# Cross-attention with column-normalised softmax, projection, ReLU and residual over 32 batches

A Trainium2 kernel in Tile, and a series of changes to it. Each change is traced through the code, then its result is given.

For each of 32 batches the kernel forms keys and projected values from `x`, then walks the 1024 query rows in eight blocks of 128: scores on the tensor engine, a row softmax on the scalar and vector engines, and a product with the values that accumulates in `pair(2)` and `pair(3)`. Operands are split into three `F32R` forms, `HIGH`, `LOW` and `REST`, whose three products add up to the full product. The row blocks are also summed into `acc`, whose column sums plus `EPS` give the divisor, with its reciprocal in `rc`. All eight PSUM banks are one tile, and SBUF tiles share slots by tag, with one slot for `z`, `xe`, `xf` and `acc`, three for `ef` and four for `raw`. The `InOrder` wrappers keep each compute engine's calls in code order, and tracked dependencies order the engines and transfers among themselves.

## The reference

~~~python
import numpy as np
import jax
import jax.numpy as jnp
def _softmax(x, axis=-1):
    return jax.nn.softmax(x, axis=axis)
def _gelu(x):
    return jax.nn.gelu(x, approximate=True)
def _silu(x):
    return jax.nn.silu(x)
def _sigmoid(x):
    return jax.nn.sigmoid(x)
def _layernorm(x, axis=-1, eps=1e-05):
    m = jnp.mean(x, axis=axis, keepdims=True)
    v = jnp.var(x, axis=axis, keepdims=True)
    return (x - m) / jnp.sqrt(v + eps)
def _scatter_add(tgt, idx, src, axis=0):
    return tgt.at[idx].add(src)
def _segment_sum(src, seg, n):
    return jax.ops.segment_sum(src, seg, n)
kernel_name = 'mk_xattn_seq_d1_seqx_r2_879c67'
def setup_inputs(seed: int=0):
    np.random.seed(seed)
    _w = jnp.asarray
    def _rec_inputs():
        import jax
        import jax.numpy as jnp
        _rk = jax.random.key(seed)
        x = 7.22e-05 + 1 * jax.random.normal(jax.random.fold_in(_rk, 1), (32, 256, 1024), jnp.float32)
        _lenS = 256 - jax.random.randint(jax.random.fold_in(_rk, 7), (32,), 0, max(1, 256 // 4) + 1, jnp.int32)
        _lenS2 = 256 - jax.random.randint(jax.random.fold_in(_rk, 8), (32,), 0, max(1, 256 // 4) + 1, jnp.int32)
        _ctx_2048P = jax.random.normal(jax.random.fold_in(_rk, 11), (32, 16, 1024), jnp.float32)
        _ctx_2048c = jax.random.dirichlet(jax.random.fold_in(_rk, 511), 0.3 * jnp.ones((16,), jnp.float32), (32, 256))
        _ctx_2048t = jnp.einsum('bsk,bkd->bsd', _ctx_2048c, _ctx_2048P)
        _ctx_2048t = _ctx_2048t * jax.lax.rsqrt(jnp.mean(jnp.square(_ctx_2048t)) + 1e-12) * 0.953939
        ctx_2048 = 4.13588e-05 + 0.999923 * (_ctx_2048t + 0.3 * jax.random.normal(jax.random.fold_in(_rk, 611), (32, 256, 1024), jnp.float32))
        return (x, ctx_2048)
    x, ctx_2048 = _rec_inputs()
    def _L0_xattn_setup():
        import jax, jax.numpy as jnp
        import numpy as np
        B, C, N = (8, 256, 1024)
        key = jax.random.key(seed)
        ks = jax.random.split(key, 7)
        s = 1.0 / np.sqrt(C)
        return {'x': jax.random.normal(ks[0], (B, C, N), dtype=jnp.float32), 'y': jax.random.normal(ks[1], (B, C, N), dtype=jnp.float32), 'w_qk': jax.random.normal(ks[2], (C, C), dtype=jnp.float32) * s, 'w_v': jax.random.normal(ks[3], (C, C), dtype=jnp.float32) * s, 'b_v': jax.random.normal(ks[4], (C,), dtype=jnp.float32) * s, 'w_t': jax.random.normal(ks[5], (C, C), dtype=jnp.float32) * s, 'b_t': jax.random.normal(ks[6], (C,), dtype=jnp.float32) * s}
    _L0_xattn_all = _L0_xattn_setup()
    _L0_xattn_in = {k: v for k, v in _L0_xattn_all.items() if k in ('w_qk', 'w_v', 'b_v', 'w_t', 'b_t')}
    del _L0_xattn_all
    return {'x': x, 'ctx_2048': ctx_2048, 'L0_xattn_w_qk': _L0_xattn_in['w_qk'], 'L0_xattn_w_v': _L0_xattn_in['w_v'], 'L0_xattn_b_v': _L0_xattn_in['b_v'], 'L0_xattn_w_t': _L0_xattn_in['w_t'], 'L0_xattn_b_t': _L0_xattn_in['b_t']}
def reference(x, ctx_2048, L0_xattn_w_qk, L0_xattn_w_v, L0_xattn_b_v, L0_xattn_w_t, L0_xattn_b_t):
    import jax
    import jax.numpy as jnp
    def _L0_xattn_ref(x, y, w_qk, w_v, b_v, w_t, b_t):
        import jax, jax.numpy as jnp
        import numpy as np
        B, C, N = (8, 256, 1024)
        x_q = jnp.einsum('oc,bcn->bno', w_qk, y)
        x_k = jnp.einsum('oc,bcn->bon', w_qk, x)
        x_v = jnp.einsum('oc,bcn->bon', w_v, x) + b_v[None, :, None]
        energy = jnp.einsum('bnc,bcm->bnm', x_q, x_k)
        attention = jax.nn.softmax(energy, axis=-1)
        attention = attention / (1e-07 + attention.sum(axis=1, keepdims=True))
        x_r = jnp.einsum('bcn,bnm->bcm', x_v, attention)
        x_r = jax.nn.relu(jnp.einsum('oc,bcn->bon', w_t, x - x_r) + b_t[None, :, None])
        return x + x_r
    x = _L0_xattn_ref(x, ctx_2048, L0_xattn_w_qk, L0_xattn_w_v, L0_xattn_b_v, L0_xattn_w_t, L0_xattn_b_t)
    return x
_drawn_inputs = setup_inputs
def setup_inputs(seed=0):
    import zlib
    import numpy as np
    out = dict(_drawn_inputs(seed))
    spreads = {}
    factors = {}
    for name, (base, spread) in spreads.items():
        noise = np.random.default_rng([zlib.crc32(name.encode()), seed]).standard_normal(out[name].shape)
        drawn = base * np.exp(spread * noise) if base else spread * noise
        out[name] = jnp.asarray(drawn.astype(out[name].dtype))
    for name, factor in factors.items():
        out[name] = (out[name] * factor).astype(out[name].dtype)
    return out
~~~

## The kernel

This version passes the check below.

~~~python
from contextlib import ExitStack, nullcontext
import concourse.bass as bass
import concourse.tile as tile
from concourse import mybir
from concourse.bass import ts
from concourse.masks import make_identity
from concourse._compat import with_exitstack
F32 = mybir.dt.float32
F32R = mybir.dt.float32r
AF = mybir.ActivationFunctionType
ALU = mybir.AluOpType
AX = mybir.AxisListType
@with_exitstack
def kernel_body(
    ctx: ExitStack,
    tc: tile.TileContext,
    x: bass.AP,
    y: bass.AP,
    w_qk: bass.AP,
    w_v: bass.AP,
    b_v: bass.AP,
    w_t: bass.AP,
    b_t: bass.AP,
    out: bass.AP,
):
    nc = tc.nc
    B, C, N = x.shape
    P = 128
    KC = C // P
    NT = N // P
    MB = 512
    MH = N // MB
    HT = NT // 2
    EPS = 1e-7
    G32 = 32
    NG = P // G32
    NB = N // G32
    UP = 4096.0
    FORMS = 3
    HIGH, LOW, REST = range(FORMS)
    ORDER = (HIGH, REST, LOW)
    const = ctx.enter_context(tc.tile_pool(name="const", bufs=1))
    ps_m = ctx.enter_context(tc.tile_pool(name="ps_m", bufs=1, space=bass.MemoryType.PSUM))
    one = ctx.enter_context(tc.tile_pool(name="one", bufs=1))
    yp = ctx.enter_context(tc.tile_pool(name="yp", bufs=3))
    ep = ctx.enter_context(tc.tile_pool(name="ep", bufs=3))
    rawp = ctx.enter_context(tc.tile_pool(name="rawp", bufs=4))
    sp = ctx.enter_context(tc.tile_pool(name="sp", bufs=4))
    class InOrder:
        def __init__(self, engine):
            self.engine = engine
            self.last = None
        def __getattr__(self, name):
            def call(*args, **kwargs):
                behind = nullcontext() if self.last is None else tc.issue_after(self.last.ins)
                with behind:
                    self.last = getattr(self.engine, name)(*args, **kwargs)
                return self.last
            return call
    pe, dve, act, pool = (InOrder(g) for g in (nc.tensor, nc.vector, nc.scalar, nc.gpsimd))
    load = nc.sync.dma_start
    banks = ps_m.tile([P, 8, MB], F32, name="banks")
    def pair(j):
        return banks[:, 2 * j : 2 * j + 2]
    def flat(p):
        return p.rearrange("p h m -> p (h m)")
    def value(v):
        return v.bitcast(F32)
    def accumulate(into, from_):
        return pool.dma_start(into, from_, accum_op=ALU.add)
    stage = one.tile([P, KC, N], F32, tag="z", name="stage")
    def two(j):
        return stage.rearrange("p k n -> p (k n)")[:, 2 * j * C : 2 * (j + 1) * C].rearrange(
            "p (k c) -> p k c", k=KC
        )
    wqk, wv, wt = two(0), two(1), two(2)
    ident = two(3)[:, 0, :P]
    bt = two(3)[:, 0, P : P + KC].rearrange("p (k o) -> p k o", o=1)
    bv = two(3)[:, 1]
    for k, start in enumerate((load, act.dma_start)):
        start(wqk[:, k], w_qk[ts(k, P)])
    def raw(name):
        return rawp.tile([P, N], F32, tag="raw", name=name)
    def raw_x(name, b, k, by=load):
        to = raw(f"{name}_{b}_{k}")
        by(to, x[b, ts(k, P)])
        return to
    def y_half(b, half):
        return y[b].rearrange("(k p) n -> p k n", p=P)[:, :, ts(half, MB)]
    x0 = [raw_x("x", 0, 0)]
    load(wt, w_t.rearrange("(k p) c -> p k c", p=P))
    load(wv, w_v.rearrange("(k p) c -> p k c", p=P))
    x0.append(raw_x("x", 0, 1))
    few = const.tile([P, P], F32, name="few")
    dve.memset(few, 0.0)
    parts = const.tile([P, NB, NG + 1], F32, name="parts")
    dve.memset(parts[:, :, NG], EPS)
    sc = const.tile([P, NB, 1], F32, name="sc")
    ubias = const.tile([P, KC, 1], F32, name="ubias")
    xbias = const.tile([P, KC, 1], F32, name="xbias")
    for _ in range(5):
        pe.matmul(banks[:, 7, :P], few, few, start=True, stop=True)
    make_identity(nc, ident)
    work = one.tile([P, 4, KC * C], F32, tag="xe", name="work")
    def area(j):
        return work[:, j].rearrange("p (k c) -> p k c", k=KC)
    class Weights:
        def __init__(self, name, p, by, d):
            self.forms = const.tile([P, FORMS, KC, C], F32R, name=name)
            self.p, self.by, self.d = p, by, d
            self.h, self.l, self.r = (self.forms[:, j] for j in range(FORMS))
        def high(self, at=slice(0, KC)):
            act.mul(self.h[:, at], self.p[:, at], self.by)
        def minus_high(self):
            dve.scalar_tensor_tensor(self.d, self.p, self.by, value(self.h), ALU.mult, ALU.subtract)
        def low(self):
            act.mul(self.l, self.d, UP)
        def rest(self):
            dve.scalar_tensor_tensor(self.r, self.p, self.by, value(self.l), ALU.mult, ALU.subtract)
    def matmul(into, lhs, rhs, start, stop):
        pe.matmul(into, lhs, rhs, start=start, stop=stop, skip_group_check=True)
    class Queries:
        def __init__(self, q):
            self.b, self.half = divmod(q, MH)
            self.from_ = raw(f"y_{self.b}_{self.half}").rearrange("p (k n) -> p k n", k=KC)
            load(self.from_, y_half(self.b, self.half))
        def high(self):
            self.f = yp.tile([P, FORMS, KC, MB], F32R, tag="yf", name=f"yf_{self.b}_{self.half}")
            act.copy(self.f[:, HIGH], self.from_)
        def minus(self):
            act.mul(self.f[:, REST], value(self.f[:, HIGH]), -1.0)
        def rest(self):
            accumulate(self.f[:, REST], y_half(self.b, self.half))
        def scaled(self):
            act.mul(self.f[:, LOW], value(self.f[:, HIGH]), 1.0 / UP)
        def low(self):
            accumulate(value(self.f[:, LOW]), value(self.f[:, REST]))
    class Right:
        def __init__(self, p, forms):
            self.p = flat(p)
            self.forms = forms
        def high(self):
            act.mul(self.forms[0], self.p, 1.0 / UP)
        def low(self):
            dve.scalar_tensor_tensor(
                self.forms[1], value(self.forms[0]), -UP, self.p, ALU.mult, ALU.add
            )
        def rest(self):
            dve.scalar_tensor_tensor(
                self.forms[2], self.p, 1.0 / UP, value(self.forms[1]), ALU.mult, ALU.subtract
            )
    class Batch:
        def __init__(self, b):
            self.b = b
            self.at = b % 2
            self.row, self.ef, self.uf = {}, {}, []
        def load_x(self):
            self.xr = [raw_x("x", self.b, k) for k in range(KC)]
        def x_high(self, k):
            if k == 0:
                self.xf = one.tile([P, FORMS, KC, N], F32R, tag="xf", name=f"xf_{self.b}")
            act.copy(self.xf[:, HIGH, k], self.xr[k])
        def x_rest(self, k):
            pool.tensor_tensor(
                self.xf[:, REST, k], self.xr[k], value(self.xf[:, HIGH, k]), ALU.subtract
            )
        def x_scaled(self, k):
            act.mul(self.xf[:, LOW, k], value(self.xf[:, HIGH, k]), 1.0 / UP)
        def x_low(self, k):
            accumulate(value(self.xf[:, LOW, k]), value(self.xf[:, REST, k]))
        def channels(self, p, w, i):
            for h in range(MH):
                for j in ORDER:
                    for k in range(KC):
                        matmul(
                            p[:, h],
                            w[:, j, k, ts(i, P)],
                            self.xf[:, j, k, ts(h, MB)],
                            j == ORDER[0] and k == 0,
                            j == ORDER[-1] and k == KC - 1,
                        )
        def keys(self, i):
            if i == 0:
                self.gf = one.tile([P, FORMS, KC, N], F32R, tag="gf", name=f"gf_{self.b}")
            p = pair((self.at + i) % 2)
            self.channels(p, gw.forms, i)
            return Right(p, [self.gf[:, j, i] for j in range(FORMS)])
        def first_keys(self, j, k):
            if not hasattr(self, "gf"):
                self.gf = one.tile([P, FORMS, KC, N], F32R, tag="gf", name=f"gf_{self.b}")
            for i in range(KC):
                for h in range(MH):
                    matmul(
                        pair(i)[:, h],
                        gw.forms[:, j, k, ts(i, P)],
                        self.xf[:, j, k, ts(h, MB)],
                        j == ORDER[0] and k == 0,
                        j == LOW and k == KC - 1,
                    )
            return [Right(pair(i), [self.gf[:, f, i] for f in range(FORMS)]) for i in range(KC)]
        def values(self, q):
            p = pair(2 if q else 3 if self.b == 0 else self.at)
            for t in range(HT):
                for j in ORDER:
                    for k in range(KC):
                        matmul(
                            p[:, t // 2, ts(t % 2, C)],
                            self.xf[:, j, k, ts(q * HT + t, P)],
                            vw.forms[:, j, k],
                            t % 2 == 0 and j == ORDER[0] and k == 0,
                            j == ORDER[-1] and k == KC - 1,
                        )
            u = one.tile([P, FORMS, HT * C], F32R, tag=f"uf{q}", name=f"uf_{self.b}_{q}")
            self.uf.append(u)
            return Right(p, [u[:, j] for j in range(FORMS)])
        def straight(self, c, to=3):
            self.channels(pair(to), tw, c)
            self.x_from = pair(to)
        def straight_out(self, c, halves=None):
            if not hasattr(self, "xe"):
                self.xe = one.tile([P, KC, N], F32, tag="xe", name=f"xe_{self.b}")
            at = slice(0, MH) if halves is None else halves
            act.activation(
                self.xe[:, c].rearrange("p (h m) -> p h m", h=MH)[:, at],
                self.x_from[:, at],
                AF.Identity,
                bias=xbias[:, c],
                scale=1.0,
            )
        def place(self, n):
            return pair((self.at + 1 + n) % 2)
        def energy(self, n, halves=range(MH)):
            p = self.place(n)
            yf = ys[self.b * MH + n // HT].f
            for h in halves:
                for j in ORDER:
                    for k in range(KC):
                        matmul(
                            p[:, h],
                            yf[:, j, k, ts(n % HT, P)],
                            self.gf[:, j, k, ts(h, MB)],
                            j == ORDER[0] and k == 0,
                            j == ORDER[-1] and k == KC - 1,
                        )
        def lowest(self, n):
            low = sp.tile([P, 1], F32, tag="nm", name=f"nm_{self.b}_{n}")
            dve.tensor_reduce(low, flat(self.place(n)), AX.X, ALU.min)
            self.row[n] = low
        def exp(self, n):
            rs = sp.tile([P, 1], F32, tag="rs", name=f"rs_{self.b}_{n}")
            p = flat(self.place(n))
            act.activation(p, p, AF.Exp, bias=self.row[n], scale=-1.0, accum_out=rs)
            self.row[n] = rs
        def recip(self, n):
            ri = sp.tile([P, 1], F32, tag="ri", name=f"ri_{self.b}_{n}")
            dve.reciprocal(ri, self.row[n])
            self.row[n] = ri
        def high(self, n, h):
            if n not in self.ef:
                self.ef[n] = ep.tile([P, FORMS, N], F32R, tag="ef", name=f"ef_{self.b}_{n}")
            act.mul(self.ef[n][:, HIGH, ts(h, MB)], self.place(n)[:, h], self.row[n])
        def rest(self, n, h):
            f = self.ef[n][:, :, ts(h, MB)]
            dve.scalar_tensor_tensor(
                f[:, REST], self.place(n)[:, h], self.row[n], value(f[:, HIGH]), ALU.mult, ALU.subtract
            )
        def scaled(self, n):
            act.mul(self.ef[n][:, LOW], value(self.ef[n][:, HIGH]), 1.0 / UP)
        def low(self, n):
            f = self.ef[n]
            pool.tensor_tensor(f[:, LOW], value(f[:, LOW]), value(f[:, REST]), ALU.add)
        def share(self, n, halves=range(MH)):
            p, ri = self.place(n), self.row[n]
            if n == 0:
                self.acc = one.tile([P, N], F32, tag="acc", name=f"acc_{self.b}")
            for h in halves:
                a = self.acc[:, ts(h, MB)]
                if n == 0:
                    dve.tensor_scalar(a, p[:, h], ri, None, ALU.mult)
                else:
                    dve.scalar_tensor_tensor(a, p[:, h], ri, a, ALU.mult, ALU.add)
        def forms(self, n):
            for h in range(MH):
                self.high(n, h)
                self.rest(n, h)
            self.scaled(n)
            self.low(n)
        def attention(self, n, parts=None):
            u = self.uf[n // HT][:, :, ts(n % HT, C)]
            for c, h in parts or [(c, h) for c in range(KC) for h in range(MH)]:
                for j in ORDER:
                    matmul(
                        pair(2 + c)[:, h],
                        u[:, j, ts(c, P)],
                        self.ef[n][:, j, ts(h, MB)],
                        n == 0 and j == ORDER[0],
                        n == NT - 1 and j == ORDER[-1],
                    )
        def columns(self):
            dve.tensor_reduce(
                parts[:, :, 0],
                self.acc.rearrange("p (j r) -> p j r", r=G32),
                AX.X,
                ALU.add,
                apply_transpose=True,
            )
        def inverse(self):
            def moved(out_, in_):
                dve.tensor_reduce(out_, in_.unsqueeze(2), AX.X, ALU.add)
            s = sc[:, :, 0]
            for a in range(1, NG):
                moved(parts[:G32, :, a], parts[ts(a, G32), :, 0])
            dve.tensor_reduce(s[:G32], parts[:G32], AX.X, ALU.add)
            dve.reciprocal(s[:G32], s[:G32])
            moved(s[G32 : 2 * G32], s[:G32])
            moved(s[2 * G32 :], s[: 2 * G32])
            rc = one.tile([P, NB, G32], F32, tag="rc", name=f"rc_{self.b}")
            self.rc = rc.rearrange("p j r -> p (j r)")
            dve.transpose(self.rc, sc.to_broadcast([P, NB, G32]))
        def divided(self, c):
            if c == 0:
                self.z = one.tile([P, KC, N], F32, tag="z", name=f"z_{self.b}")
            dve.scalar_tensor_tensor(
                self.z[:, c], flat(pair(2 + c)), ubias[:, c], self.rc, ALU.add, ALU.mult
            )
        def joined(self, c):
            pool.tensor_tensor(self.z[:, c], self.z[:, c], self.xe[:, c], ALU.add)
        def relu(self, c):
            act.activation(self.z[:, c], self.z[:, c], AF.Relu)
        def load_out(self):
            self.xo = [raw_x("xo", self.b, c) for c in range(KC)]
        def put(self, c):
            pool.tensor_tensor(self.z[:, c], self.z[:, c], self.xo[c], ALU.add)
            load(out[self.b, ts(c, P)], self.z[:, c])
        def end_sum(self, c):
            pool.tensor_tensor(self.xo[c], self.xo[c], self.xe[:, c], ALU.add)
        def end_least(self, c):
            act.mul(self.xe[:, c], self.xe[:, c], -1.0)
        def finish(self, c, h):
            if c == 0 and h == 0:
                self.z = one.tile([P, KC, N], F32, tag="z", name=f"z_{self.b}")
            at = ts(h, MB)
            p, zh, xh = pair(2 + c)[:, h], self.z[:, c, at], self.xo[c][:, at]
            final = (c, h) == (KC - 1, MH - 1)
            dve.scalar_tensor_tensor(p, p, ubias[:, c], self.rc[:, at], ALU.add, ALU.mult)
            dve.tensor_tensor(zh, p, self.xe[:, c, at], ALU.max)
            (dve if final else pool).tensor_tensor(zh, zh, xh, ALU.add)
            load(out[self.b, ts(c, P), at], zh)
    def square(into, left, right):
        for i in range(KC):
            for k in range(KC):
                matmul(
                    into[:, i, :C], left[:, k, ts(i, P)], right[:, k], k == 0, k == KC - 1
                )
    ys = {}
    cur = Batch(0)
    ys[0] = Queries(0)
    load(bv, b_v.rearrange("(o c) -> o c", o=1).to_broadcast([P, C]))
    ys[1] = Queries(1)
    load(bt, b_t.rearrange("(k p o) -> p k o", p=P, o=1))
    square(pair(2), wqk, wqk)
    cur.xf = one.tile([P, FORMS, KC, N], F32R, tag="xf", name="xf_0")
    cur.xr = x0
    xh, xl, xd = (cur.xf[:, j] for j in (HIGH, LOW, REST))
    def x_rest(k):
        dve.tensor_tensor(xd[:, k], x0[k], value(xh[:, k]), ALU.subtract)
    def x_low(k):
        dve.scalar_tensor_tensor(
            xl[:, k], value(xh[:, k]), 1.0 / UP, value(xd[:, k]), ALU.mult, ALU.add
        )
    gw = Weights("gw", pair(2)[:, :, :C], -UP, area(0))
    dve.tensor_copy(xh[:, 0], x0[0])
    x_rest(0)
    for k in range(KC):
        gw.high(ts(k, 1))
    for i in range(KC):
        for k in range(KC):
            pe.transpose(banks[:, 6, i * C + k * P : i * C + (k + 1) * P], wt[:, k, ts(i, P)], ident)
    wtT = one.tile([P, N], F32, tag="acc", name="wtT")[:, : KC * C]
    act.copy(wtT, banks[:, 6])
    gw.minus_high()
    cur.first_keys(HIGH, 0)
    gw.low()
    x_low(0)
    square(pair(3), wv, wtT.rearrange("p (k c) -> p k c", k=KC))
    gw.rest()
    act.copy(xh[:, 1], x0[1])
    cur.first_keys(HIGH, 1)
    vw = Weights("vw", pair(3)[:, :, :C], -UP, area(1))
    vw.high()
    x_rest(1)
    vw.minus_high()
    vw.low()
    cur.first_keys(REST, 0)
    cur.first_keys(LOW, 0)
    x_low(1)
    cur.first_keys(REST, 1)
    vw.rest()
    product = area(3)
    wtb = sp.tile([P, KC], F32, tag="wtb", name="wtb")
    def biases():
        for k in range(KC):
            act.activation(product[:, k], product[:, k], AF.Copy, accum_out=wtb[:, k : k + 1])
        act.mul(ubias[:, :, 0], wtb, EPS)
        for k in range(KC):
            act.activation(
                xbias[:, k], wtb[:, k : k + 1], AF.Identity, bias=bt[:, k], scale=-1.0
            )
    y0 = ys[0]
    y0.high()
    k0, k1 = cur.first_keys(LOW, 1)
    pool.tensor_tensor(y0.f[:, REST], y0.from_, value(y0.f[:, HIGH]), ALU.subtract)
    k1.high()
    k1.low()
    k0.high()
    k1.rest()
    k0.low()
    k0.rest()
    y0.scaled()
    pool.tensor_tensor(y0.f[:, LOW], value(y0.f[:, LOW]), value(y0.f[:, REST]), ALU.add)
    tw = const.tile([P, FORMS, KC, C], F32R, name="tw")
    th, tl, td = (tw[:, j].rearrange("p k c -> p (k c)") for j in range(FORMS))
    wd = work[:, 2]
    ys[2] = Queries(2)
    first_order = [(1, 0), (1, 1), (0, 0), (0, 1)]
    last = None
    for b in range(B - 1):
        nxt = Batch(b + 1)
        if b == 0:
            v0 = cur.values(0)
            v0.high()
            v1 = cur.values(1)
            v0.low()
            v0.rest()
            act.copy(th, wtT)
            pool.tensor_tensor(wd, wtT, value(th), ALU.subtract)
            pool.tensor_tensor(
                product, wt, bv.unsqueeze(1).to_broadcast([P, KC, C]), ALU.mult
            )
            ys[1].high()
            v1.high()
            act.mul(tl, wd, UP)
            pool.tensor_tensor(td, wtT, value(tl), ALU.subtract)
            cur.energy(0)
            cur.lowest(0)
            v1.low()
            ys[1].minus()
            ys[1].rest()
            biases()
            cur.exp(0)
            cur.energy(1)
            cur.recip(0)
            v1.rest()
            cur.forms(0)
            ys[1].scaled()
            ys[1].low()
            cur.lowest(1)
            cur.share(0)
            cur.straight(0)
            cur.exp(1)
            cur.straight_out(0)
            cur.recip(1)
            cur.straight(1, 2)
            for h in range(MH):
                cur.high(1, h)
                cur.rest(1, h)
            cur.straight_out(1)
            cur.scaled(1)
            cur.low(1)
        else:
            v0 = cur.values(0)
            v0.high()
            cur.energy(0)
            cur.lowest(0)
            v0.low()
            v1 = cur.values(1)
            cur.exp(0)
            cur.recip(0)
            v1.high()
            v0.rest()
            cur.forms(0)
            cur.straight(0)
            cur.straight_out(0)
            last.relu(0)
            last.load_out()
            last.put(0)
            cur.share(0)
            v1.low()
            cur.energy(1)
            cur.lowest(1)
            v1.rest()
            cur.exp(1)
            cur.recip(1)
            cur.straight(1)
            cur.straight_out(1, ts(0, 1))
            for h in range(MH):
                cur.high(1, h)
                cur.rest(1, h)
            cur.straight_out(1, ts(1, 1))
            cur.scaled(1)
            cur.low(1)
        nxt.load_x()
        cur.energy(2)
        cur.share(1)
        for n in range(2, NT):
            if n > 2:
                cur.energy(n)
            cur.lowest(n)
            if n > 2:
                cur.share(n - 1)
            cur.exp(n)
            cur.recip(n)
            cur.forms(n)
            cur.attention(n - 2, first_order if b + n == 2 else None)
            if n == 2:
                nxt.x_high(0)
                nxt.x_rest(0)
            elif n == 3:
                nxt.x_high(1)
                nxt.x_rest(1)
                nxt.x_scaled(0)
            elif n == 4:
                nxt.x_scaled(1)
                nxt.x_low(0)
                nxt.x_low(1)
            if last and n == 5:
                last.relu(1)
                last.put(1)
            elif n == 5:
                ys[2].high()
                ys[2].minus()
                ys[2].rest()
            elif n == 6 and not last:
                ys[2].scaled()
                ys[2].low()
        k0 = nxt.keys(0)
        cur.share(NT - 1)
        k0.high()
        k0.low()
        k0.rest()
        cur.columns()
        cur.inverse()
        cur.attention(NT - 2)
        later = [q for q in (2 * b + 3, 2 * b + 4) if q < B * MH]
        k1 = nxt.keys(1)
        for q in later:
            ys[q] = Queries(q)
            ys[q].high()
            ys[q].minus()
            if q == later[0]:
                k1.high()
            ys[q].rest()
            ys[q].scaled()
        k1.low()
        k1.rest()
        cur.attention(NT - 1)
        for c in range(KC):
            cur.divided(c)
            cur.joined(c)
        for q in later:
            ys[q].low()
        last, cur = cur, nxt
    units = [(n, c, h) for n in range(NT - 2) for c in range(KC) for h in range(MH)]
    def attend(count):
        for _ in range(count):
            n, c, h = units.pop(0)
            cur.attention(n, [(c, h)])
    v0 = cur.values(0)
    v0.high()
    cur.energy(0)
    cur.lowest(0)
    v0.low()
    v1 = cur.values(1)
    cur.exp(0)
    cur.recip(0)
    v1.high()
    v0.rest()
    cur.forms(0)
    cur.straight(0)
    cur.straight_out(0)
    last.relu(0)
    last.load_out()
    last.put(0)
    cur.share(0)
    v1.low()
    cur.energy(1)
    cur.lowest(1)
    v1.rest()
    cur.straight(1)
    cur.energy(2)
    cur.exp(1)
    cur.straight_out(1, ts(0, 1))
    cur.recip(1)
    more_ef = one.tile([P, KC, FORMS, N], F32R, tag="xf", name="more_ef")
    for n in (3, 4):
        cur.ef[n] = more_ef[:, n - 3]
    for n in range(1, NT):
        if n > 1:
            cur.exp(n)
            cur.recip(n)
        cur.high(n, 0)
        cur.share(n, [1])
        cur.rest(n, 0)
        if n == 1:
            cur.straight_out(1, ts(1, 1))
        if n + 1 < NT:
            cur.lowest(n + 1)
        cur.high(n, 1)
        cur.share(n, [0])
        cur.rest(n, 1)
        if n + 2 < NT:
            cur.energy(n + 2)
            attend(3)
        cur.scaled(n)
        cur.low(n)
        if n == 2:
            last.relu(1)
            last.put(1)
            cur.load_out()
        elif n == 4:
            cur.end_sum(0)
        elif n == 5:
            cur.end_sum(1)
    attend(len(units))
    cur.columns()
    cur.inverse()
    for c in range(KC):
        cur.end_least(c)
    for c in range(KC):
        for h in range(MH):
            for n in (NT - 2, NT - 1):
                cur.attention(n, [(c, h)])
            cur.finish(c, h)
_INS = [
    "x", "ctx_2048", "L0_xattn_w_qk", "L0_xattn_w_v", "L0_xattn_b_v", "L0_xattn_w_t", "L0_xattn_b_t",
]
_OUTS = [((32, 256, 1024), "float32")]
def kernel(**inputs):
    import numpy as _np
    import concourse.bacc as _bacc
    import concourse.tile as _tile
    from concourse import mybir as _mybir
    from concourse.bass_utils import run_bass_kernel_spmd as _run
    nc = _bacc.Bacc("TRN2", target_bir_lowering=False, num_devices=1)
    arrays, args = {}, []
    for name in _INS:
        a = _np.ascontiguousarray(inputs[name])
        arrays[f"in_{name}_dram"] = a
        args.append(nc.dram_tensor(f"in_{name}_dram", a.shape, _mybir.dt.from_np(a.dtype), kind="ExternalInput").ap())
    for i, (shape, dtype) in enumerate(_OUTS):
        dt = _mybir.dt.from_np(_np.dtype(dtype))
        args.append(nc.dram_tensor(f"out_{i}_dram", shape, dt, kind="ExternalOutput").ap())
    with _tile.TileContext(nc) as tc:
        kernel_body(tc, *args)
    r = _run(nc, [arrays], core_ids=[0])
    got = tuple(r.results[0][f"out_{i}_dram"] for i in range(len(_OUTS)))
    return got[0]
~~~

## The check

Each version is built for the chip and then run in the instruction-level simulator with its race detector on. The run must end, and the outputs must be finite and agree with the reference within bounds. A version can fail by a data race (a PSUM bank conflict among them), a semaphore race, a deadlock, NaN or inf, wrong values, a read of memory that it has not written, or a refusal by the build. The simulator fills memory that was never written with NaN and refuses most reads of bytes that still belong to an earlier tile. Tile gives a tile its slot at its first write; tiles of one tag take their slots in the order in which the code first writes them, while other ready work may be reordered; a deadlock over slots is found when the kernel is built.

## Change 1, to the kernel above

~~~diff
--- before.py
+++ after.py
@@ -87,12 +87,12 @@
         return to
     def y_half(b, half):
         return y[b].rearrange("(k p) n -> p k n", p=P)[:, :, ts(half, MB)]
-    x0 = [raw_x("x", 0, 0)]
+    x0 = [raw_x("x", 0, k) for k in range(KC)]
     load(wt, w_t.rearrange("(k p) c -> p k c", p=P))
-    load(wv, w_v.rearrange("(k p) c -> p k c", p=P))
-    x0.append(raw_x("x", 0, 1))
     few = const.tile([P, P], F32, name="few")
     dve.memset(few, 0.0)
+    eps = const.tile([P, NB], F32, name="eps")
+    dve.memset(eps, EPS / NG)
     parts = const.tile([P, NB, NG + 1], F32, name="parts")
     dve.memset(parts[:, :, NG], EPS)
     sc = const.tile([P, NB, 1], F32, name="sc")
@@ -195,7 +195,7 @@
                         gw.forms[:, j, k, ts(i, P)],
                         self.xf[:, j, k, ts(h, MB)],
                         j == ORDER[0] and k == 0,
-                        j == LOW and k == KC - 1,
+                        j == ORDER[-1] and k == KC - 1,
                     )
             return [Right(pair(i), [self.gf[:, f, i] for f in range(FORMS)]) for i in range(KC)]
         def values(self, q):
@@ -354,6 +354,7 @@
                 )
     ys = {}
     cur = Batch(0)
+    load(wv, w_v.rearrange("(k p) c -> p k c", p=P))
     ys[0] = Queries(0)
     load(bv, b_v.rearrange("(o c) -> o c", o=1).to_broadcast([P, C]))
     ys[1] = Queries(1)
@@ -373,41 +374,37 @@
     x_rest(0)
     for k in range(KC):
         gw.high(ts(k, 1))
+    act.copy(xh[:, 1], x0[1])
+    gw.minus_high()
+    cur.first_keys(HIGH, 0)
+    gw.low()
+    x_rest(1)
+    gw.rest()
     for i in range(KC):
         for k in range(KC):
             pe.transpose(banks[:, 6, i * C + k * P : i * C + (k + 1) * P], wt[:, k, ts(i, P)], ident)
     wtT = one.tile([P, N], F32, tag="acc", name="wtT")[:, : KC * C]
     act.copy(wtT, banks[:, 6])
-    gw.minus_high()
-    cur.first_keys(HIGH, 0)
-    gw.low()
+    cur.first_keys(HIGH, 1)
     x_low(0)
     square(pair(3), wv, wtT.rearrange("p (k c) -> p k c", k=KC))
-    gw.rest()
-    act.copy(xh[:, 1], x0[1])
-    cur.first_keys(HIGH, 1)
+    cur.first_keys(REST, 0)
     vw = Weights("vw", pair(3)[:, :, :C], -UP, area(1))
     vw.high()
-    x_rest(1)
+    cur.first_keys(REST, 1)
+    x_low(1)
     vw.minus_high()
+    product = area(3)
+    dve.tensor_tensor(product, wt, bv.unsqueeze(1).to_broadcast([P, KC, C]), ALU.mult)
     vw.low()
-    cur.first_keys(REST, 0)
-    cur.first_keys(LOW, 0)
-    x_low(1)
-    cur.first_keys(REST, 1)
     vw.rest()
-    product = area(3)
     wtb = sp.tile([P, KC], F32, tag="wtb", name="wtb")
-    def biases():
-        for k in range(KC):
-            act.activation(product[:, k], product[:, k], AF.Copy, accum_out=wtb[:, k : k + 1])
-        act.mul(ubias[:, :, 0], wtb, EPS)
-        for k in range(KC):
-            act.activation(
-                xbias[:, k], wtb[:, k : k + 1], AF.Identity, bias=bt[:, k], scale=-1.0
-            )
+    dve.tensor_reduce(wtb, product, AX.X, ALU.add)
+    dve.tensor_scalar(ubias[:, :, 0], wtb, EPS, None, ALU.mult)
+    dve.tensor_tensor(xbias[:, :, 0], bt[:, :, 0], wtb, ALU.subtract)
     y0 = ys[0]
     y0.high()
+    cur.first_keys(LOW, 0)
     k0, k1 = cur.first_keys(LOW, 1)
     pool.tensor_tensor(y0.f[:, REST], y0.from_, value(y0.f[:, HIGH]), ALU.subtract)
     k1.high()
@@ -434,9 +431,6 @@
             v0.rest()
             act.copy(th, wtT)
             pool.tensor_tensor(wd, wtT, value(th), ALU.subtract)
-            pool.tensor_tensor(
-                product, wt, bv.unsqueeze(1).to_broadcast([P, KC, C]), ALU.mult
-            )
             ys[1].high()
             v1.high()
             act.mul(tl, wd, UP)
@@ -446,7 +440,6 @@
             v1.low()
             ys[1].minus()
             ys[1].rest()
-            biases()
             cur.exp(0)
             cur.energy(1)
             cur.recip(0)
~~~

The change reorders the opening loads, weight forms and `first_keys` calls, computes `ubias` and `xbias` early on the vector engine, and adds a constant `eps`. Two things are to be checked: whether each bank of `pair(0)` and `pair(1)` sums all six `first_keys` products with its start first and every operand form written, and whether the new `wtb`, `ubias` and `xbias` equal the values of `biases()`.

The calls now run `(HIGH, 0)`, `(HIGH, 1)`, `(REST, 0)`, `(REST, 1)`, `(LOW, 0)`, `(LOW, 1)`. Each sends one 512-column matmul to each of the four banks. Start is true only for `(HIGH, 0)` and stop only for `(LOW, 1)`, since `ORDER[-1]` is `LOW`. `pe` chains its calls, and the Trainium skill's page "TensorE: Matmul & The Clock Gate" states that matmuls start and complete in program order. The forms are written earlier in the code: `gw.rest()` and `x_rest(1)` before the transposes, `x_low(0)` before `square(pair(3), ...)`, and `x_low(1)` before `vw.minus_high()`. Every bank therefore sums six products of written operands.

`wt[p, k, c]` is row `k * P + p` of `w_t`, so reducing `product` over `AX.X` sums `w_t` times `b_v` over 256 channels, the same elements that `accum_out` summed. `ubias` is `wtb` times `EPS` in both forms. `bt - wtb` is what `Identity` yields with scale -1.0 and bias `bt`. The loads of `wt`, `bv` and `bt` stand above these lines, and `eps` is only written.

Verdict: it passes the check.

Result: the version passed the check.

## Change 2, on top of change 1

~~~diff
--- before.py
+++ after.py
@@ -266,8 +266,8 @@
             )
         def scaled(self, n):
             act.mul(self.ef[n][:, LOW], value(self.ef[n][:, HIGH]), 1.0 / UP)
-        def low(self, n):
-            f = self.ef[n]
+        def low(self, n, at=slice(0, None)):
+            f = self.ef[n][:, :, at]
             pool.tensor_tensor(f[:, LOW], value(f[:, LOW]), value(f[:, REST]), ALU.add)
         def share(self, n, halves=range(MH)):
             p, ri = self.place(n), self.row[n]
@@ -314,9 +314,19 @@
             dve.reciprocal(s[:G32], s[:G32])
             moved(s[G32 : 2 * G32], s[:G32])
             moved(s[2 * G32 :], s[: 2 * G32])
+            self.turned()
+        def turned(self):
             rc = one.tile([P, NB, G32], F32, tag="rc", name=f"rc_{self.b}")
             self.rc = rc.rearrange("p j r -> p (j r)")
             dve.transpose(self.rc, sc.to_broadcast([P, NB, G32]))
+        def group_sums(self, into, of, start):
+            pe.matmul(into, few, of, start=start, stop=not start, skip_group_check=True)
+        def end_inverse(self):
+            into = self.place(NT - 2)[:, 0, :NB]
+            self.group_sums(into, eps, True)
+            self.group_sums(into, parts[:, :, 0], False)
+            dve.reciprocal(sc[:, :, 0], into)
+            self.turned()
         def divided(self, c):
             if c == 0:
                 self.z = one.tile([P, KC, N], F32, tag="z", name=f"z_{self.b}")
@@ -332,20 +342,43 @@
         def put(self, c):
             pool.tensor_tensor(self.z[:, c], self.z[:, c], self.xo[c], ALU.add)
             load(out[self.b, ts(c, P)], self.z[:, c])
-        def end_sum(self, c):
-            pool.tensor_tensor(self.xo[c], self.xo[c], self.xe[:, c], ALU.add)
-        def end_least(self, c):
-            act.mul(self.xe[:, c], self.xe[:, c], -1.0)
-        def finish(self, c, h):
-            if c == 0 and h == 0:
-                self.z = one.tile([P, KC, N], F32, tag="z", name=f"z_{self.b}")
+        def end_sum(self, c, at=slice(0, None)):
+            xo = self.xo[c][:, at]
+            pool.tensor_tensor(xo, xo, self.xe[:, c, at], ALU.add)
+        def end_least(self, c, at=slice(0, None)):
+            act.mul(self.xe[:, c, at], self.xe[:, c, at], -1.0)
+        def piece(self, c, h):
             at = ts(h, MB)
-            p, zh, xh = pair(2 + c)[:, h], self.z[:, c, at], self.xo[c][:, at]
-            final = (c, h) == (KC - 1, MH - 1)
-            dve.scalar_tensor_tensor(p, p, ubias[:, c], self.rc[:, at], ALU.add, ALU.mult)
-            dve.tensor_tensor(zh, p, self.xe[:, c, at], ALU.max)
-            (dve if final else pool).tensor_tensor(zh, zh, xh, ALU.add)
-            load(out[self.b, ts(c, P), at], zh)
+            return pair(2 + c)[:, h], self.z[:, c, at], self.xe[:, c, at], self.xo[c][:, at]
+        def divide(self, c, h, to):
+            dve.scalar_tensor_tensor(
+                to, pair(2 + c)[:, h], ubias[:, c], self.rc[:, ts(h, MB)], ALU.add, ALU.mult
+            )
+        def finish(self, c, h, last=False):
+            p, zh, least, xh = self.piece(c, h)
+            self.divide(c, h, p)
+            to = p if last else zh
+            dve.tensor_tensor(to, p, least, ALU.max)
+            (dve if last else pool).tensor_tensor(zh, to, xh, ALU.add)
+            load(out[self.b, ts(c, P), ts(h, MB)], zh)
+        def open_first(self, c, h):
+            self.z = one.tile([P, KC, N], F32, tag="z", name=f"z_{self.b}")
+            p, zh, xe, xh = self.piece(c, h)
+            self.divide(c, h, zh)
+            pool.tensor_tensor(zh, zh, xe, ALU.add)
+            act.activation(zh, zh, AF.Relu)
+        def close_first(self, c, h):
+            p, zh, xe, xh = self.piece(c, h)
+            pool.tensor_tensor(zh, zh, xh, ALU.add)
+            load(out[self.b, ts(c, P), ts(h, MB)], zh)
+    def gather_groups():
+        two_groups = 2 * G32
+        pool.tensor_tensor(
+            few[:, :two_groups], ident[:, :two_groups], ident[:, two_groups:], ALU.add
+        )
+        pool.tensor_tensor(few[:, :G32], few[:, :G32], few[:, G32:two_groups], ALU.add)
+        for a in range(1, NG):
+            pool.tensor_copy(few[:, ts(a, G32)], few[:, :G32])
     def square(into, left, right):
         for i in range(KC):
             for k in range(KC):
@@ -505,6 +538,8 @@
             cur.recip(n)
             cur.forms(n)
             cur.attention(n - 2, first_order if b + n == 2 else None)
+            if b == 0 and n == 4:
+                gather_groups()
             if n == 2:
                 nxt.x_high(0)
                 nxt.x_rest(0)
@@ -587,6 +622,7 @@
     more_ef = one.tile([P, KC, FORMS, N], F32R, tag="xf", name="more_ef")
     for n in (3, 4):
         cur.ef[n] = more_ef[:, n - 3]
+    AHEAD, BEHIND = (2, 2, 0, 0, 0), (2, 2, 3, 3, 3)
     for n in range(1, NT):
         if n > 1:
             cur.exp(n)
@@ -600,10 +636,13 @@
             cur.lowest(n + 1)
         cur.high(n, 1)
         cur.share(n, [0])
+        if n == NT - 1:
+            break
         cur.rest(n, 1)
         if n + 2 < NT:
+            attend(AHEAD[n - 1])
             cur.energy(n + 2)
-            attend(3)
+            attend(BEHIND[n - 1])
         cur.scaled(n)
         cur.low(n)
         if n == 2:
@@ -611,19 +650,35 @@
             last.put(1)
             cur.load_out()
         elif n == 4:
-            cur.end_sum(0)
+            cur.end_sum(0, ts(1, MB))
         elif n == 5:
             cur.end_sum(1)
+    n = NT - 1
+    half = rawp.tile([P, MB], F32, tag="raw", name="half")
+    act.mul(half, cur.place(n)[:, 1], cur.row[n])
+    cur.scaled(n)
+    cur.end_least(0, ts(1, MB))
+    cur.end_least(1)
+    cur.low(n, ts(0, MB))
+    f = cur.ef[n][:, :, ts(1, MB)]
+    pool.tensor_tensor(f[:, REST], half, value(f[:, HIGH]), ALU.subtract)
+    cur.low(n, ts(1, MB))
     attend(len(units))
     cur.columns()
-    cur.inverse()
+    def end_attention(c, h):
+        for n in (NT - 2, NT - 1):
+            cur.attention(n, [(c, h)])
+    cur.end_inverse()
     for c in range(KC):
-        cur.end_least(c)
+        cur.attention(NT - 2, [(c, 0)])
+    cur.attention(NT - 1, [(0, 0)])
+    cur.open_first(0, 0)
+    cur.attention(NT - 1, [(1, 0)])
+    cur.finish(1, 0)
+    cur.close_first(0, 0)
     for c in range(KC):
-        for h in range(MH):
-            for n in (NT - 2, NT - 1):
-                cur.attention(n, [(c, h)])
-            cur.finish(c, h)
+        end_attention(c, 1)
+        cur.finish(c, 1, c == KC - 1)
 _INS = [
     "x", "ctx_2048", "L0_xattn_w_qk", "L0_xattn_w_v", "L0_xattn_b_v", "L0_xattn_w_t", "L0_xattn_b_t",
 ]
~~~

The change rebuilds `few` as a group-sum matrix, has `end_inverse` sum columns by matmul, and splits the last batch's closing work into halves. Two things are to be checked: whether `few`, `eps` and `parts` give every partition of `into` its column sum plus `EPS`, and whether both halves of the last `ef` tile's `REST` and `LOW` are written before `attention` reads them.

The first add in `gather_groups` puts `ident` columns r and r + 64 together for r below 64, the second folds columns 32 to 63 onto 0 to 31, and three copies repeat that block. So `few[p, m]` is 1 where p and m agree modulo 32. A matmul is `lhsT.T @ rhs` (the Trainium skill, "TensorE: Matmul & The Clock Gate"), hence each `into[m, j]` sums four partitions. With start, `eps` gives 4 × `EPS / NG` = `EPS`; without start, `parts[:, :, 0]` adds the four group sums of one column. All 128 partitions are covered. The call at `b == 0` reads `ident` ahead of `divided(0)`, which needs the slot of `stage`.

For block 7 the loop writes `HIGH` in both halves and `REST` in half 0, then breaks. Afterwards `half` receives the scaled exponentials of half 1, and `scaled` fills `LOW` in both halves. `low(n, ts(0, MB))` completes half 0; the gpsimd subtract writes `REST` of half 1, and the second `low` completes it. Every `attention(NT - 1, ...)` stands after these lines, so its reads of a half depend on that half's writes.

Verdict: it passes the check.

Result: the version passed the check.

## Change 3, on top of change 2

~~~diff
--- before.py
+++ after.py
@@ -538,7 +538,7 @@
             cur.recip(n)
             cur.forms(n)
             cur.attention(n - 2, first_order if b + n == 2 else None)
-            if b == 0 and n == 4:
+            if b == 1 and n == 4:
                 gather_groups()
             if n == 2:
                 nxt.x_high(0)
~~~

The change moves the single call of `gather_groups()` from the first batch's pass of the loop to the second's, still at `n == 4`. Two things are to be checked: whether `ident`, a part of `stage`, still owns the slot of tag `z` when `gather_groups` reads it, and whether `few` holds the group matrix before `group_sums` reads it.

`ident` is `two(3)[:, 0, :P]`, a view of `stage`, and `stage` holds the only slot of tag `z` (`bufs=1`). It is released when all its accessors are done, and the first add in `gather_groups`, now in batch 1, is one of them. `z_0` is first written by `divided(0)` at the end of batch 0, so that instruction waits for the add.

The add is issued through `pool`, which chains its calls in code order. Ahead of it stand the `joined` calls of batch 0, which read `z_0`. They need `divided(0)`, which needs the slot of `stage`, which needs the add, which stands behind `joined`. The circle is closed. Behind it `last.relu(0)` and `last.put(0)` also need `z_0`, so `xo_0_0` and `xo_0_1` keep two of the four `raw` slots. `x_2_0` and `x_2_1` keep the others, since `nxt.x_high` follows `last.relu(0)` on `act`, and the load of `y_2_1` finds none.

For `few`, batch 1 precedes the last batch, where `group_sums` reads it. That order is right in the code, but the circle is met first, at build.

Verdict: it deadlocks.

Result: the version deadlocked.

~~~text
DeadlockException: Deadlock detected!
Tile z_0_667 (needed by I-668, InstTensorScalarPtr from kernel.py::57) is waiting for a slot of tag 'z' of pool 'one' (bufs=1); all of that tag's slots are held by stage_77.
Tile y_2_1_1125 (needed by I-1126, InstDMACopy from kernel.py::126) is waiting for a slot of tag 'raw' of pool 'rawp' (bufs=4); all of that tag's slots are held by x_2_0_818, x_2_1_820, xo_0_0_768, xo_0_1_770.
If the tiles on a line above must be live at the same time, raise bufs= for their tag or give some of them another tag.
  line 701, in kernel: with _tile.TileContext(nc) as tc:
~~~

## Change 4, on top of change 2

~~~diff
--- before.py
+++ after.py
@@ -372,13 +372,11 @@
             pool.tensor_tensor(zh, zh, xh, ALU.add)
             load(out[self.b, ts(c, P), ts(h, MB)], zh)
     def gather_groups():
-        two_groups = 2 * G32
-        pool.tensor_tensor(
-            few[:, :two_groups], ident[:, :two_groups], ident[:, two_groups:], ALU.add
+        dve.tensor_reduce(few[:, :G32], ident.rearrange("p (a r) -> p r a", r=G32), AX.X, ALU.add)
+        dve.tensor_copy(
+            few[:, G32:].rearrange("p (a r) -> p a r", r=G32),
+            few[:, :G32].unsqueeze(1).to_broadcast([P, NG - 1, G32]),
         )
-        pool.tensor_tensor(few[:, :G32], few[:, :G32], few[:, G32:two_groups], ALU.add)
-        for a in range(1, NG):
-            pool.tensor_copy(few[:, ts(a, G32)], few[:, :G32])
     def square(into, left, right):
         for i in range(KC):
             for k in range(KC):
~~~

The change builds `few` in `gather_groups` with one vector-engine reduction of `ident` and one broadcast copy, in place of the gpsimd adds and copies. Two things are to be checked: whether the rearranged reduction and the broadcast give `few` a one exactly where row and column agree modulo `G32`, and whether the reduction's read of `ident` precedes the handover of tag `z` to `z_0`.

`ident.rearrange("p (a r) -> p r a", r=G32)` presents column 32a + r as element (r, a), and the reduction adds the four values of a for each r. Row p of the identity has its single one in column p, so `few[p, r]` becomes 1 where r equals p mod 32 and 0 elsewhere, exactly. The copy views columns 32 to 127 as three blocks of 32 and reads columns 0 to 31 under a broadcast over the block index, so source and destination share no element. All 128 columns then hold a one exactly where row and column agree modulo `G32`.

`ident` lies in `stage`, which owns the one slot of tag `z`. The call is at `b == 0`, `n == 4`, and `z_0` is first written by `divided(0)`, after that row loop. Both are `dve` calls, chained in code order with the reduction ahead. The slot passes on only when every access of `stage` is done, this read included. The reduction needs nothing from `z_0`: it touches `ident` and `few`, whose earlier readers are the five opening matmuls.

Verdict: it passes the check.

Result: the version passed the check.

## Change 5, to the kernel above

~~~diff
--- before.py
+++ after.py
@@ -87,10 +87,8 @@
         return to
     def y_half(b, half):
         return y[b].rearrange("(k p) n -> p k n", p=P)[:, :, ts(half, MB)]
-    x0 = [raw_x("x", 0, 0)]
+    x0 = [raw_x("x", 0, k) for k in range(KC)]
     load(wt, w_t.rearrange("(k p) c -> p k c", p=P))
-    load(wv, w_v.rearrange("(k p) c -> p k c", p=P))
-    x0.append(raw_x("x", 0, 1))
     few = const.tile([P, P], F32, name="few")
     dve.memset(few, 0.0)
     parts = const.tile([P, NB, NG + 1], F32, name="parts")
@@ -354,6 +352,7 @@
                 )
     ys = {}
     cur = Batch(0)
+    load(wv, w_v.rearrange("(k p) c -> p k c", p=P))
     ys[0] = Queries(0)
     load(bv, b_v.rearrange("(o c) -> o c", o=1).to_broadcast([P, C]))
     ys[1] = Queries(1)
@@ -373,6 +372,12 @@
     x_rest(0)
     for k in range(KC):
         gw.high(ts(k, 1))
+    act.copy(xh[:, 1], x0[1])
+    gw.minus_high()
+    cur.first_keys(HIGH, 0)
+    gw.low()
+    x_rest(1)
+    gw.rest()
     for i in range(KC):
         for k in range(KC):
             pe.transpose(banks[:, 6, i * C + k * P : i * C + (k + 1) * P], wt[:, k, ts(i, P)], ident)
~~~

The change loads both `x0` tiles first and `wv` later, and inserts a second copy of six opening steps ahead of the transposes while the original steps stay. Two things are to be checked: whether the repeated `first_keys(HIGH, 0)` leaves its product counted once in `pair(0)` and `pair(1)`, and whether the rewritten `gw.forms` and `cur.xf` parts hold the same values for every matmul reading them.

Every matmul of `first_keys(HIGH, 0)` has start true, because `j == ORDER[0] and k == 0` holds throughout that call. The Trainium skill's page "PSUM — Partial Sum Buffer" states that such a matmul clears the written bits of its bank and overwrites. Each of the eight outputs of the two calls covers a full 512-column bank, and no other `first_keys` call stands between them. `pe` keeps their order, so the second call replaces the first, and the five later calls add to one copy.

`gw.high` still runs once per part, so `gw.h` never changes. The second `minus_high` and `rest` read `pair(2)[:, :, :C]` again, and the second `low` reads the rewritten `d`; the transposes write bank 6 and `square(pair(3), ...)` banks 6 and 7, so `pair(2)` still holds the same square. `d`, `l` and `r` come out equal. `xh[:, 1]` is copied twice by `act` from the same `x0[1]`, and `xd[:, 1]` is the same difference twice.

`first_keys(HIGH, 0)` reads only `gw.h` and `xh[:, 0]`, which are not rewritten. The `REST` and `LOW` calls follow the second writes, and `wv` is loaded before its product.

Verdict: it passes the check.

Result: the version passed the check.

## Change 6, on top of change 2

~~~diff
--- before.py
+++ after.py
@@ -622,8 +622,8 @@
     more_ef = one.tile([P, KC, FORMS, N], F32R, tag="xf", name="more_ef")
     for n in (3, 4):
         cur.ef[n] = more_ef[:, n - 3]
-    AHEAD, BEHIND = (2, 2, 0, 0, 0), (2, 2, 3, 3, 3)
-    for n in range(1, NT):
+    AHEAD, BEHIND = (3, 2, 1, 0, 0), (1, 2, 3, 3, 3)
+    for n in range(1, NT - 1):
         if n > 1:
             cur.exp(n)
             cur.recip(n)
@@ -636,8 +636,6 @@
             cur.lowest(n + 1)
         cur.high(n, 1)
         cur.share(n, [0])
-        if n == NT - 1:
-            break
         cur.rest(n, 1)
         if n + 2 < NT:
             attend(AHEAD[n - 1])
@@ -654,31 +652,34 @@
         elif n == 5:
             cur.end_sum(1)
     n = NT - 1
-    half = rawp.tile([P, MB], F32, tag="raw", name="half")
-    act.mul(half, cur.place(n)[:, 1], cur.row[n])
-    cur.scaled(n)
+    f = cur.ef[n] = ep.tile([P, FORMS, N], F32R, tag="ef", name="ef_last")
+    share = rawp.tile([P, N], F32, tag="raw", name="share")
+    cur.exp(n)
+    cur.recip(n)
+    for h in range(MH):
+        act.mul(share[:, ts(h, MB)], cur.place(n)[:, h], cur.row[n])
+        cur.share(n, [MH - 1 - h])
+    for h in range(MH):
+        at = ts(h, MB)
+        act.copy(f[:, HIGH, at], share[:, at])
+        pool.tensor_tensor(f[:, REST, at], share[:, at], value(f[:, HIGH, at]), ALU.subtract)
+        act.mul(f[:, LOW, at], value(f[:, HIGH, at]), 1.0 / UP)
+        cur.low(n, at)
     cur.end_least(0, ts(1, MB))
     cur.end_least(1)
-    cur.low(n, ts(0, MB))
-    f = cur.ef[n][:, :, ts(1, MB)]
-    pool.tensor_tensor(f[:, REST], half, value(f[:, HIGH]), ALU.subtract)
-    cur.low(n, ts(1, MB))
     attend(len(units))
     cur.columns()
-    def end_attention(c, h):
-        for n in (NT - 2, NT - 1):
-            cur.attention(n, [(c, h)])
+    cur.attention(NT - 2, [(0, 0)])
     cur.end_inverse()
-    for c in range(KC):
-        cur.attention(NT - 2, [(c, 0)])
+    cur.attention(NT - 2, [(1, 0)])
     cur.attention(NT - 1, [(0, 0)])
     cur.open_first(0, 0)
-    cur.attention(NT - 1, [(1, 0)])
-    cur.finish(1, 0)
-    cur.close_first(0, 0)
-    for c in range(KC):
-        end_attention(c, 1)
-        cur.finish(c, 1, c == KC - 1)
+    for c, h in ((1, 0), (0, 1), (1, 1)):
+        for n in (NT - 2, NT - 1)[1 - h :]:
+            cur.attention(n, [(c, h)])
+        cur.finish(c, h, c == h == 1)
+        if h == 0:
+            cur.close_first(0, 0)
 _INS = [
     "x", "ctx_2048", "L0_xattn_w_qk", "L0_xattn_w_v", "L0_xattn_b_v", "L0_xattn_w_t", "L0_xattn_b_t",
 ]
~~~

The change takes the last row block out of the loop, builds its forms from a new tile `share`, and regroups the `attend` and closing `attention` calls. Two things are to be checked: whether every bank of `pair(2)` and `pair(3)` receives each block's `attention` exactly once before `open_first` or `finish` reads it, and whether `ef_last` and `share` obtain slots whose earlier readers precede them in every queue.

`units` holds 6 × 4 = 24 entries. The loop takes 4, 4, 4, 3 and 3 of them at `n` from 1 to 5, and `attend(len(units))` takes the remaining 6. No unit is taken before the `low` of its block. Block 6 goes to (0, 0) ahead of `end_inverse` and to (1, 0) after it. Block 7 goes to (0, 0) before `open_first`. In the closing loop `(NT - 2, NT - 1)[1 - h :]` is only block 7 for (1, 0), and both blocks for (0, 1) and (1, 1), each followed by `finish`. Every bank thus gets eight blocks once before it is read.

Tag `ef` has three slots, first written by blocks 0, 1, 2, 5, 6 and then `ef_last`; blocks 3 and 4 use `more_ef`. With 5 and 6 live, `ef_last` takes the slot of block 2, whose four units are issued in iteration 3. Tag `raw` has four slots. `xo_31_0` and `xo_31_1` stay live, and `share` needs a third; the readers of `xo_30_0` and `xo_30_1` are `put(0)` before the loop and `put(1)` at `n == 2`. None of these readers waits for `ef_last` or `share`.

Verdict: it passes the check.

Result: the version passed the check.
